# A change to a kernel

A Trainium2 kernel in raw Bass. Each change is traced through the code before it is run; then its result is given, and at the end why.

## The inputs

From the reference program:

~~~python
kernel_name = 'mk_perceiver_d1_seqx_r8_c0bf85'
~~~

The reference program's inputs, by name, type and shape:

~~~text
x: float32 [32, 64, 128]
ctx_1024: float32 [32, 1601, 128]
L0_xattn_Wq: float32 [128, 1024]
L0_xattn_bq: float32 [1024]
L0_xattn_Wk: float32 [128, 1024]
L0_xattn_bk: float32 [1024]
L0_xattn_Wv: float32 [128, 1024]
L0_xattn_bv: float32 [1024]
L0_xattn_Wo: float32 [1024, 128]
L0_xattn_bo: float32 [128]
L0_attn_time_maa_k: float32 [1, 1, 128]
L0_attn_time_maa_v: float32 [1, 1, 128]
L0_attn_time_maa_r: float32 [1, 1, 128]
L0_attn_time_maa_g: float32 [1, 1, 128]
L0_attn_time_decay: float32 [16, 1]
L0_attn_time_faaaa: float32 [16, 1]
L0_attn_Wr: float32 [128, 128]
L0_attn_Wk: float32 [128, 128]
L0_attn_Wv: float32 [128, 128]
L0_attn_Wg: float32 [128, 128]
L0_attn_Wo: float32 [128, 128]
L0_attn_ln_w: float32 [128]
L0_attn_ln_b: float32 [128]
L0_ffn_W_fc: float32 [512, 128]
L0_ffn_ln_w: float32 [512]
L0_ffn_ln_b: float32 [512]
L0_ffn_W_proj: float32 [128, 512]
~~~

## The kernel

This version passes the check below.

~~~python
from contextlib import ExitStack
import numpy as np
import concourse.bass as bass
from concourse import mybir
F32 = mybir.dt.float32
F32R = mybir.dt.float32r
ALU = mybir.AluOpType
ACT = mybir.ActivationFunctionType
X = mybir.AxisListType.X
P = 128
B, T, D = 32, 64, 128
NT = B * T // P
H, DK = 16, 64
HP = H // 2
RH, RN = 16, 8
HG = 4
NGR = RH // HG
FH = 512
NK = FH // P
SCALE = DK ** -0.5
GT = 2
NG = NT // GT
GTOK = GT * P
GB = GTOK // T
LN_EPS = 1e-5
GN_EPS = 1e-5 * 64
GAMMA_EPS = 1e-6
RSQRT_SEED = 0x5F3759DF
NEWTON_STEPS = 3
POINTS = 8
STATS_POINT = 6
LN_X, LN_HIDDEN, LN_RWKV, LN_FFN = range(4)
MASKED = -3.0e38
DECAY_CAP = 1e30
COL_BQ, COL_BK, COL_MAA, COL_GNW, COL_GNB, COL_LNW, COL_LNB, NCOL = 0, 8, 16, 20, 21, 22, 26, 30
C_ID, C_CEN, C_AVG, C_ONES, C_CAUSAL, C_EXP, C_LOWER, C_DIAG, C_HEADM, C_GNEPS, NCONST = (
    0, 128, 256, 384, 512, 576, 640, 704, 768, 772, 773)
def shape_constants():
    c = np.zeros((P, NCONST), np.float32)
    i = np.arange(P)
    t = np.arange(T)
    same = (i[:, None] // RN == i[None, :] // RN).astype(np.float32) / RN
    c[:, C_ID:C_CEN] = np.eye(P)
    c[:, C_CEN:C_AVG] = np.eye(P) - same
    c[:, C_AVG:C_ONES] = same
    c[:, C_ONES:C_CAUSAL] = 1.0 / (FH * D)
    c[:, C_CAUSAL:C_EXP] = np.where(t[None, :] > (i % T)[:, None], MASKED, 0.0)
    c[:, C_EXP:C_LOWER] = np.maximum(t[None, :] - (i % T)[:, None] - 1, 0)
    c[:, C_LOWER:C_DIAG] = t[None, :] > (i % T)[:, None]
    c[:, C_DIAG:C_HEADM] = t[None, :] == (i % T)[:, None]
    c[:, C_GNEPS] = GN_EPS
    c[:, C_HEADM:C_GNEPS] = (i[:, None] // RN) % HG == np.arange(HG)[None, :]
    return c
class Ticket:
    def __init__(self, sem, value):
        self.sem, self.value = sem, value
class Queue:
    def __init__(self, name, new_sem):
        self.name, self.new_sem = name, new_sem
        self.steps, self.sems, self.counts, self.seen = [], {}, {}, {}
    def after(self, *tickets):
        for t in tickets:
            if t is not None and self.seen.get(id(t.sem), 0) < t.value:
                self.seen[id(t.sem)] = t.value
                self.steps.append(("wait", t.sem, t.value))
    def do(self, build, stage=None, by=1):
        if stage is None:
            self.steps.append(("run", build, None, 0))
            return None
        if stage not in self.sems:
            self.sems[stage] = self.new_sem(f"{self.name}_{stage}")
            self.counts[stage] = 0
        self.counts[stage] += by
        self.steps.append(("run", build, self.sems[stage], by))
        return Ticket(self.sems[stage], self.counts[stage])
    def play(self, engine):
        for s in self.steps:
            if s[0] == "wait":
                engine.wait_ge(s[1], s[2])
            else:
                made = s[1](engine)
                if s[2] is not None:
                    made.then_inc(s[2], s[3])
def build_block(nc, x, ctxT, w_q, w_k, w_v, w_o, rows, dec_u, cols, w_rwkv, w_fc, w_proj, consts, out):
    with ExitStack() as stack:
        def sb(name, shape, dt=F32):
            return stack.enter_context(nc.sbuf_tensor(name, shape, dt))
        def new_sem(name):
            return stack.enter_context(nc.semaphore(name))
        pe, act, dve, pool, sp = (Queue(n, new_sem) for n in ("pe", "act", "dve", "pool", "sp"))
        const = sb("const", [P, NCONST])
        col = sb("col", [P, NCOL])
        x_tok = sb("x_tok", [P, NT, D])
        cT = sb("cT", [P, B * T])
        w_raw = sb("w_raw", [P, 3, H * DK])
        w_hi = sb("w_hi", [P, 3, H * DK], F32R)
        w_lo = sb("w_lo", [P, 3, H * DK], F32R)
        wo_sb = sb("wo_sb", [P, HP, D])
        bo_bc = sb("bo_bc", [P, D])
        bv_bc = sb("bv_bc", [P, H * DK])
        decu_bc = sb("decu_bc", [P, 2 * RH])
        wrk = sb("wrk", [P, 5, D])
        wmatT = sb("wmatT", [P, RH, T])
        wfc_raw = sb("wfc_raw", [P, FH])
        wpr_raw = sb("wpr_raw", [P, NK * D])
        wfc_t = sb("wfc_t", [P, FH], F32R)
        wpr_t = sb("wpr_t", [P, NK, D])
        gamma = sb("gamma", [P, 6])
        xT_hi, xT_lo, cT_hi, cT_lo = (sb(n, [P, 2, GTOK], F32R) for n in ("xT_hi", "xT_lo", "cT_hi", "cT_lo"))
        x3_hi, x3_lo = (sb(n, [P, GTOK], F32R) for n in ("x3_hi", "x3_lo"))
        q_sb, k_sb = (sb(n, [P, 2, HP, GTOK]) for n in ("q_sb", "k_sb"))
        v_sb = sb("v_sb", [P, 2, GT, H * DK])
        s_sb, e_sb = (sb(n, [P, 2, HP, 2, T]) for n in ("s_sb", "e_sb"))
        pT_sb, o_sb = (sb(n, [P, 2, HP, P]) for n in ("pT_sb", "o_sb"))
        s_max, s_sum, s_rec = (sb(n, [P, 2, HP, 2]) for n in ("s_max", "s_sum", "s_rec"))
        xn_tok = sb("xn_tok", [P, 3, GT, D])
        xs = sb("xs", [P, 2, GB, T + 1])
        xx = sb("xx", [P, GB, T])
        mixed = sb("mixed", [P, 4, GTOK])
        r_exp = w_raw[:, 0, :].rearrange("p (b m i) -> p b m i", m=HG, i=T)
        attw = w_raw[:, 1:3, :].rearrange("p a n -> p (a n)").rearrange("p (g s n) -> p g s n", g=NGR, s=GT)
        kv_sb = sb("kv_sb", [P, 2, 2, GTOK])
        g_sb = sb("g_sb", [P, 2, GTOK])
        yT, yc, sq, sd, zT = (sb(n, [P, GTOK]) for n in ("yT", "yc", "sq", "sd", "zT"))
        h_tok = sb("h_tok", [P, GT, FH])
        hT = sb("hT", [P, NK, GTOK])
        ln_stat = sb("ln_stat", [P, 4, GT, 6])
        ln_mv = sb("ln_mv", [P, 4, GT, 2])
        ln_var = sb("ln_var", [P, 4, GT])
        ln_half = sb("ln_half", [P, 4, GT], mybir.dt.int32)
        ln_y = sb("ln_y", [P, 4, GT])
        ln_a = sb("ln_a", [P, 4, GT])
        bank = [stack.enter_context(nc.psum_tensor(f"bank{i}", [P, 512], F32)) for i in range(8)]
        bank_read = [None] * 8
        bank_turn = [0]
        def take(n=1):
            got = []
            while len(got) < n:
                i = bank_turn[0] % 8
                bank_turn[0] += 1
                if bank_read[i] != "open":
                    pe.after(bank_read[i])
                    bank_read[i] = "open"
                    got.append(i)
            return got
        ident = const[:, C_ID:C_ID + P]
        centre = const[:, C_CEN:C_CEN + P]
        average = const[:, C_AVG:C_AVG + P]
        flat = lambda v: v.rearrange("p t d -> p (t d)")
        def load(queue, name, dst, src):
            return queue.do(lambda e: e.dma_start(dst, src), f"load_{name}", 16)
        xparts = ((0, 1), (1, 2), (2, 4), (4, NG))
        def load_x(i):
            a, b = xparts[i]
            return load(sp, f"x{i}", flat(x_tok[:, a * GT:b * GT, :]), x[:, a * GTOK:b * GTOK])
        def load_c(i):
            a, b = xparts[i]
            return load(sp, f"ctx{i}", cT[:, a * GTOK:b * GTOK], ctxT[:, a * GTOK:b * GTOK])
        part_of = lambda g: next(i for i, (a, b) in enumerate(xparts) if a <= g < b)
        ld_x, ld_c = [load_x(0)], []
        ld_w = [load(act, "wq", w_raw[:, 0, :], w_q)]
        ld_const = load(sp, "const", const[:, :], consts)
        ld_c.append(load_c(0))
        ld_w.append(load(act, "wk", w_raw[:, 1, :], w_k))
        ld_col = load(act, "col", col[:, :], cols)
        ld_w.append(load(act, "wv", w_raw[:, 2, :], w_v))
        ld_x.append(load_x(1))
        ld_c.append(load_c(1))
        ld_bv = load(sp, "bv", bv_bc[:, :], rows[0:1, 0:H * DK].to_broadcast([P, H * DK]))
        ld_bo = load(sp, "bo", bo_bc[:, :], rows[0:1, H * DK:].to_broadcast([P, D]))
        for i in (2, 3):
            ld_x.append(load_x(i))
            ld_c.append(load_c(i))
        ld_wo = load(sp, "wo", wo_sb[:, :, :].rearrange("p c n -> p (c n)"), w_o)
        ld_decu = load(sp, "decu", decu_bc[:, :], dec_u[0:1, :].to_broadcast([P, 2 * RH]))
        ld_wrk = load(sp, "wrk", wrk[:, :, :].rearrange("p a n -> p (a n)"), w_rwkv)
        ld_fc = load(sp, "fc", wfc_raw[:, :], w_fc)
        ld_proj = load(sp, "proj", wpr_raw[:, :], w_proj)
        def ln_stats(n, tiles, ready):
            dve.after(ready)
            for j, tile in enumerate(tiles):
                s = dve.do(lambda e, j=j, tile=tile: e.bn_stats(ln_stat[:, n, j, :], tile), "ln_stats")
            dve.after(s)
            for j in range(GT):
                s = dve.do(lambda e, j=j: e.bn_aggr(ln_mv[:, n, j, :], ln_stat[:, n, j, :]), "ln_aggr")
            dve.after(s)
            s = dve.do(lambda e: e.tensor_scalar(ln_var[:, n, :], ln_mv[:, n, :, 1], LN_EPS, None, ALU.add), "ln_var")
            dve.after(s)
            s = dve.do(lambda e: e.tensor_scalar(ln_half[:, n, :], ln_var[:, n, :].bitcast(mybir.dt.int32), 1, None,
                                                 ALU.logical_shift_right), "ln_half")
            dve.after(s)
            s = dve.do(lambda e: e.tensor_scalar(ln_y[:, n, :].bitcast(mybir.dt.int32), ln_half[:, n, :], -1.0,
                                                 float(RSQRT_SEED), ALU.mult, ALU.add), "ln_seed")
            rsqrt_asked.append((n, s))
        rsqrt_asked, rsqrt_now, rsqrt_ready = [], [], {}
        def newton(last):
            if not rsqrt_now:
                rsqrt_now.extend(rsqrt_asked)
                rsqrt_asked.clear()
            if not rsqrt_now:
                return
            kinds = sorted(n for n, _ in rsqrt_now)
            some = slice(kinds[0], kinds[-1] + 1)
            assert len(kinds) == some.stop - some.start
            y, v, a = ln_y[:, some, :], ln_var[:, some, :], ln_a[:, some, :]
            pool.after(*(s for _, s in rsqrt_now))
            for step in (lambda e: e.tensor_tensor(a, y, y, ALU.mult),
                         lambda e: e.tensor_tensor(a, a, v, ALU.mult),
                         lambda e: e.tensor_scalar(a, a, -0.5, 1.5, ALU.mult, ALU.add),
                         lambda e: e.tensor_tensor(y, y, a, ALU.mult)):
                s = pool.do(step, "newton")
                pool.after(s)
            if last:
                rsqrt_ready.update({n: s for n in kinds})
                rsqrt_now.clear()
        def ln_apply(n, src, dst, stage):
            dve.after(rsqrt_ready.pop(n))
            for j in range(GT):
                s = dve.do(lambda e, j=j: e.tensor_scalar(dst[:, j, :], src[:, j, :], ln_mv[:, n, j, 0:1],
                                                          ln_y[:, n, j:j + 1], ALU.subtract, ALU.mult), stage)
            return s
        def turn_group(psum, src, ready, stage):
            pe.after(ld_const, ready)
            for j in range(GT):
                mm = pe.do(lambda e, j=j: e.transpose(psum[:, j * P:(j + 1) * P], src[:, j, :], ident),
                           stage if j == GT - 1 else None)
            return mm
        def split(raw, hi, lo, ready):
            act.after(*ready)
            rounded = act.do(lambda e: e.activation(hi, raw, ACT.Copy), "split_hi")
            pool.after(rounded, *ready)
            return pool.do(lambda e: e.tensor_tensor(lo, raw, hi.bitcast(F32), ALU.subtract), "split_lo")
        def split_bank(b, hi, lo, turned, free, stage):
            act.after(turned, free)
            rounded = act.do(lambda e: e.activation(hi, bank[b][:, 0:GTOK], ACT.Copy), stage + "_hi")
            dve.after(rounded, free)
            bank_read[b] = dve.do(lambda e: e.tensor_tensor(lo, bank[b][:, 0:GTOK], hi.bitcast(F32), ALU.subtract),
                                  stage + "_lo")
            return bank_read[b]
        w_split = [None] * 3
        xT_split, c_split, x_bo = [None] * NG, [None] * NG, [None] * NG
        q_proj, v_proj = [None] * NG, [None] * NG
        q_done, k_done, v_done = ([None] * NG for _ in range(3))
        qk_used, v_used = [None] * NG, [None] * NG
        s_mm, s_less, exp_done, p_norm, p_turned, pT_done, pv_mm, o_done, wo_mm, res_done = (
            [None] * NT for _ in range(10))
        before = lambda tickets, i, n: tickets[i - n] if i >= n else None
        def wait_rsqrt():
            for _ in range(1 + NEWTON_STEPS):
                yield
        def prefetch(g):
            tiles = x_tok[:, g * GT:(g + 1) * GT, :]
            ln_stats(LN_X, [tiles[:, j, :] for j in range(GT)], ld_x[part_of(g)])
            yield from wait_rsqrt()
            normed = ln_apply(LN_X, tiles, xn_tok[:, 0, :, :], "ln1")
            sl = slice(g * GTOK, (g + 1) * GTOK)
            c_split[g] = split(cT[:, sl], cT_hi[:, g % 2, :], cT_lo[:, g % 2, :],
                               (ld_c[part_of(g)], before(v_proj, g, 2)))
            pool.after(normed, ld_bo)
            x_bo[g] = pool.do(lambda e: e.tensor_tensor(
                tiles, tiles, bo_bc[:, :].unsqueeze(1).to_broadcast([P, GT, D]), ALU.add), "add_bo")
            yield
            b, = take()
            turned = turn_group(bank[b], xn_tok[:, 0, :, :], normed, "turn_x")
            xT_split[g] = split_bank(b, xT_hi[:, g % 2, :], xT_lo[:, g % 2, :], turned, before(q_proj, g, 2),
                                     "split_x")
            yield
        def project_qk(g, which, c):
            b, = take()
            hi, lo = ((xT_hi, xT_lo), (cT_hi, cT_lo))[which]
            pe.after(w_split[which], (xT_split, c_split)[which][g])
            for j in range(2):
                w = slice((2 * c + j) * P, (2 * c + j + 1) * P)
                o = bank[b][:, j * GTOK:(j + 1) * GTOK]
                pe.do(lambda e, w=w, o=o: e.matmul(o, w_hi[:, which, w], lo[:, g % 2, :], start=True, stop=False))
                pe.do(lambda e, w=w, o=o: e.matmul(o, w_lo[:, which, w], hi[:, g % 2, :], start=False, stop=False))
                mm = pe.do(lambda e, w=w, o=o: e.matmul(o, w_hi[:, which, w], hi[:, g % 2, :], start=False,
                                                        stop=True), "project" if j else None)
            if which == 0:
                q_proj[g] = mm
            dst = (q_sb, k_sb)[which]
            bias = (COL_BQ, COL_BK)[which] + 2 * c
            act.after(mm, ld_col, before(qk_used, g, 2))
            for j in range(2):
                done = act.do(lambda e, j=j: e.activation(
                    dst[:, g % 2, 2 * c + j, :], bank[b][:, j * GTOK:(j + 1) * GTOK], ACT.Identity,
                    bias=col[:, bias + j:bias + j + 1]), "project" if j else None)
            bank_read[b] = (q_done, k_done)[which][g] = done
        def project_v(g, n):
            tt, half = n // 2, n % 2
            b, = take()
            tok = slice(tt * P, (tt + 1) * P)
            w = slice(half * 512, half * 512 + 512)
            pe.after(w_split[2], c_split[g])
            o = bank[b][:, :]
            pe.do(lambda e: e.matmul(o, cT_lo[:, g % 2, tok], w_hi[:, 2, w], start=True, stop=False))
            pe.do(lambda e: e.matmul(o, cT_hi[:, g % 2, tok], w_lo[:, 2, w], start=False, stop=False))
            mm = pe.do(lambda e: e.matmul(o, cT_hi[:, g % 2, tok], w_hi[:, 2, w], start=False, stop=True), "project")
            v_proj[g] = mm
            dve.after(mm, ld_bv, before(v_used, g, 2))
            bank_read[b] = v_done[g] = dve.do(lambda e: e.tensor_tensor(
                v_sb[:, g % 2, tt, w], o, bv_bc[:, w], ALU.add), "project")
        def scores(t):
            g, tt, r = t // GT, t % GT, t % 2
            banks = take(2)
            pe.after(q_done[g], k_done[g])
            for c in range(HP):
                for par, b in ((0, 0), (1, 1), (0, 1), (1, 0)):
                    dk = slice(par * DK, par * DK + DK)
                    tok = slice(tt * P + b * T, tt * P + b * T + T)
                    mm = pe.do(lambda e, c=c, b=b, dk=dk, tok=tok: e.matmul(
                        bank[banks[b]][dk, c * T:(c + 1) * T], q_sb[dk, g % 2, c, tok], k_sb[dk, g % 2, c, tok],
                        start=True, stop=True), "scores" if (c, par, b) == (HP - 1, 1, 0) else None)
            s_mm[t] = qk_used[g] = mm
            dve.after(mm, before(exp_done, t, 2))
            causal = const[:, C_CAUSAL:C_CAUSAL + T].unsqueeze(1).to_broadcast([P, HP, T])
            for b in range(2):
                masked = dve.do(lambda e, b=b: e.tensor_tensor(
                    s_sb[:, r, :, b, :], bank[banks[b]][:, :].rearrange("p (c k) -> p c k", c=HP), causal,
                    ALU.add), "mask")
                bank_read[banks[b]] = masked
            dve.after(masked)
            top = dve.do(lambda e: e.tensor_reduce(s_max[:, r, :, :], s_sb[:, r, :, :, :], X, ALU.max), "max")
            pool.after(top)
            s_less[t] = pool.do(lambda e: e.tensor_tensor(
                s_sb[:, r, :, :, :], s_sb[:, r, :, :, :],
                s_max[:, r, :, :].unsqueeze(3).to_broadcast([P, HP, 2, T]), ALU.subtract), "less_max")
        def exponent(t):
            r = t % 2
            act.after(s_less[t], before(p_turned, t, 2))
            exp_done[t] = act.do(lambda e: e.activation(e_sb[:, r, :, :, :], s_sb[:, r, :, :, :], ACT.Exp,
                                                        scale=SCALE), "exp")
        def normalise(t):
            r = t % 2
            dve.after(exp_done[t])
            total = dve.do(lambda e: e.tensor_reduce(s_sum[:, r, :, :], e_sb[:, r, :, :, :], X, ALU.add), "sum")
            dve.after(total)
            rec = dve.do(lambda e: e.reciprocal(s_rec[:, r, :, :], s_sum[:, r, :, :]), "rec")
            pool.after(rec)
            p_norm[t] = pool.do(lambda e: e.tensor_tensor(
                e_sb[:, r, :, :, :], e_sb[:, r, :, :, :],
                s_rec[:, r, :, :].unsqueeze(3).to_broadcast([P, HP, 2, T]), ALU.mult), "normalise")
        def turn_probs(t):
            r = t % 2
            banks = take(2)
            pe.after(p_norm[t])
            act.after(before(pv_mm, t, 2))
            for c in range(HP):
                b = banks[c // 4]
                mm = pe.do(lambda e, b=b, c=c: e.transpose(
                    bank[b][:, (c % 4) * P:(c % 4 + 1) * P], e_sb[:, r, c, :, :].rearrange("p b k -> p (b k)"),
                    ident), "turn_p" if c % 4 == 3 else None)
                if c % 4 == 3:
                    act.after(mm)
                    bank_read[b] = act.do(lambda e, b=b, c=c: e.activation(
                        pT_sb[:, r, c - 3:c + 1, :].rearrange("p c q -> p (c q)"), bank[b][:, :], ACT.Copy),
                        "turn_p")
            p_turned[t], pT_done[t] = mm, bank_read[b]
        def values(t):
            g, tt, r = t // GT, t % GT, t % 2
            banks = take(2)
            pe.after(pT_done[t], v_done[g])
            for c in range(HP):
                for b, par in ((0, 0), (1, 1), (0, 1), (1, 0)):
                    keys = slice(b * T, b * T + T)
                    h = 2 * c + par
                    mm = pe.do(lambda e, c=c, b=b, par=par, keys=keys, h=h: e.matmul(
                        bank[banks[b]][par * DK:par * DK + DK, c * T:(c + 1) * T],
                        v_sb[keys, g % 2, tt, h * DK:(h + 1) * DK], pT_sb[keys, r, c, par * T:par * T + T],
                        start=True, stop=True), "values" if (c, b, par) == (HP - 1, 1, 0) else None)
            pv_mm[t] = v_used[g] = mm
            act.after(mm, before(wo_mm, t, 2))
            for b in range(2):
                bank_read[banks[b]] = o_done[t] = act.do(lambda e, b=b: e.activation(
                    o_sb[:, r, :, b * T:(b + 1) * T], bank[banks[b]][:, :].rearrange("p (c q) -> p c q", c=HP),
                    ACT.Copy), "values")
        def output(t):
            r = t % 2
            b, = take()
            pe.after(o_done[t], ld_wo)
            for c in range(HP):
                mm = pe.do(lambda e, c=c: e.matmul(bank[b][:, 0:D], o_sb[:, r, c, :], wo_sb[:, c, :],
                                                   start=(c == 0), stop=(c == HP - 1)),
                           "output" if c == HP - 1 else None)
            wo_mm[t] = mm
            dve.after(mm, x_bo[t // GT])
            bank_read[b] = res_done[t] = dve.do(lambda e: e.tensor_tensor(
                x_tok[:, t, :], bank[b][:, 0:D], x_tok[:, t, :], ALU.add), "output")
        decay_ready, fc_ready, proj_ready = [None], [None], [None]
        def build_decay():
            heads = lambda c: const[:, c:c + T].unsqueeze(1).to_broadcast([P, RH, T])
            tmp = w_raw[:, 2, :].rearrange("p (h i) -> p h i", h=RH)
            act.after(ld_decu, ld_const)
            a = act.do(lambda e: e.activation(decu_bc[:, 0:RH], decu_bc[:, 0:RH], ACT.Exp), "decay")
            pool.after(a)
            b = pool.do(lambda e: e.tensor_scalar(decu_bc[:, 0:RH], decu_bc[:, 0:RH], DECAY_CAP, -1.0, ALU.min,
                                                  ALU.mult), "decay")
            yield
            act.after(b)
            for h in range(RH):
                a = act.do(lambda e, h=h: e.activation(wmatT[:, h, :], const[:, C_EXP:C_EXP + T], ACT.Exp,
                                                       scale=decu_bc[:, h:h + 1]), "decay")
            yield
            pool.after(a)
            lower = pool.do(lambda e: e.tensor_tensor(wmatT[:, :, :], wmatT[:, :, :], heads(C_LOWER), ALU.mult),
                            "decay_lower")
            yield
            pool.after(w_split[2])
            diag = pool.do(lambda e: e.tensor_tensor(
                tmp, heads(C_DIAG), decu_bc[:, RH:2 * RH].unsqueeze(2).to_broadcast([P, RH, T]), ALU.mult),
                "decay_diag")
            yield
            pool.after(lower, diag)
            decay_ready[0] = pool.do(lambda e: e.tensor_tensor(wmatT[:, :, :], wmatT[:, :, :], tmp, ALU.add),
                                     "decay_sum")
            yield
        def build_ternary(raw, dst, ready, g, result, name):
            scratch = w_raw[:, 2, 0:FH]
            act.after(ready, decay_ready[0], fc_ready[0])
            total = act.do(lambda e: e.activation(scratch, raw, ACT.Abs, accum_out=gamma[:, g:g + 1]), name + "_abs")
            yield
            b, = take()
            pe.after(total, ld_const)
            mean = pe.do(lambda e: e.matmul(bank[b][:, 0:1], const[:, C_ONES:C_ONES + P], gamma[:, g:g + 1],
                                            start=True, stop=True), name + "_mean")
            dve.after(mean)
            up = dve.do(lambda e: e.tensor_scalar(gamma[:, g + 1:g + 2], bank[b][:, 0:1], GAMMA_EPS, 0.5, ALU.add,
                                                  ALU.mult), name + "_thr")
            down = dve.do(lambda e: e.tensor_scalar(gamma[:, g + 2:g + 3], bank[b][:, 0:1], GAMMA_EPS, -0.5,
                                                    ALU.add, ALU.mult), name + "_thr")
            bank_read[b] = down
            dve.after(up, down)
            below = dve.do(lambda e: e.tensor_scalar(scratch, raw, gamma[:, g + 2:g + 3], None, ALU.is_lt),
                           name + "_below")
            dve.after(below)
            result[0] = dve.do(lambda e: e.scalar_tensor_tensor(
                out=dst, in0=raw, scalar=gamma[:, g + 1:g + 2], in1=scratch, op0=ALU.is_gt, op1=ALU.subtract),
                name + "_ternary")
            yield
        def set_up():
            pool.do(lambda e: e.memset(xs[:, :, :, 0:1], 0.0), "zero")
            yield from build_decay()
            yield from build_ternary(wfc_raw[:, :], wfc_t[:, :], ld_fc, 0, fc_ready, "fc")
            yield from build_ternary(wpr_raw[:, :], wpr_t[:, :, :].rearrange("p k n -> p (k n)"), ld_proj, 3,
                                     proj_ready, "proj")
        proj2_mm, att_mm, y_mm, z_mm, fc_mm, turned_h, ffn_mm, xs_mixed = ([None] * NG for _ in range(8))
        stored = []
        def later_stages(g):
            prev = lambda tickets: before(tickets, g, 1)
            tiles = x_tok[:, g * GT:(g + 1) * GT, :]
            ln_stats(LN_RWKV, [tiles[:, j, :] for j in range(GT)], res_done[g * GT + GT - 1])
            yield from wait_rsqrt()
            normed = ln_apply(LN_RWKV, tiles, xn_tok[:, 1, :, :], "ln2")
            yield
            b, = take()
            turned = turn_group(bank[b], xn_tok[:, 1, :, :], normed, "turn_x2")
            now = xs[:, g % 2, :, 1:]
            act.after(turned, before(xs_mixed, g, 2))
            shifted = bank_read[b] = act.do(lambda e: e.activation(
                now, bank[b][:, 0:GTOK].rearrange("p (b t) -> p b t", t=T), ACT.Copy), "xs")
            pool.after(shifted, prev(xs_mixed))
            diff = pool.do(lambda e: e.tensor_tensor(xx[:, :, :], xs[:, g % 2, :, 0:T], now, ALU.subtract), "xx")
            yield
            dve.after(diff, ld_col, prev(proj2_mm))
            for m in range(4):
                mixing = xs_mixed[g] = dve.do(lambda e, m=m: e.scalar_tensor_tensor(
                    out=mixed[:, m, :].rearrange("p (b t) -> p b t", t=T), in0=xx[:, :, :],
                    scalar=col[:, COL_MAA + m:COL_MAA + m + 1], in1=now, op0=ALU.mult, op1=ALU.add), "mix")
            yield
            kv, rg = take(2)
            pe.after(mixing, ld_wrk)
            pe.do(lambda e: e.matmul(bank[kv][:, 0:GTOK], wrk[:, 1, :], mixed[:, 0, :], start=True, stop=True))
            for j in range(GT):
                mm = pe.do(lambda e, j=j: e.matmul(
                    bank[kv][:, GTOK + j * D:GTOK + (j + 1) * D], mixed[:, 1, j * P:(j + 1) * P], wrk[:, 2, :],
                    start=True, stop=True), "rwkv" if j == GT - 1 else None)
            dve.after(mm, before(y_mm, g, 2))
            kv_done = bank_read[kv] = dve.do(lambda e: e.tensor_copy(
                kv_sb[:, g % 2, :, :].rearrange("p a n -> p (a n)"), bank[kv][:, :]), "kv")
            pe.do(lambda e: e.matmul(bank[rg][:, 0:GTOK], wrk[:, 0, :], mixed[:, 2, :], start=True, stop=True))
            mm = pe.do(lambda e: e.matmul(bank[rg][:, GTOK:2 * GTOK], wrk[:, 3, :], mixed[:, 3, :], start=True,
                                          stop=True), "rwkv")
            proj2_mm[g] = mm
            act.after(mm, prev(att_mm), *w_split)
            for m in range(HG):
                r_done = act.do(lambda e, m=m: e.activation(
                    r_exp[:, :, m, :], bank[rg][:, 0:GTOK].rearrange("p (b i) -> p b i", i=T), ACT.Copy,
                    scale=const[:, C_HEADM + m:C_HEADM + m + 1]), "r")
            act.after(before(z_mm, g, 2))
            gate = bank_read[rg] = act.do(lambda e: e.activation(g_sb[:, g % 2, :], bank[rg][:, GTOK:2 * GTOK],
                                                                 ACT.Gelu), "gate")
            kT, v_tok = kv_sb[:, g % 2, 0, :], kv_sb[:, g % 2, 1, :]
            yield
            banks = take(NGR)
            pe.after(r_done, kv_done)
            for tt in range(GT):
                for par in range(2):
                    for n in range(NGR):
                        ch, seq = slice(32 * n, 32 * n + 32), 2 * tt + par
                        mm = pe.do(lambda e, tt=tt, par=par, seq=seq, n=n, ch=ch: e.matmul(
                            bank[banks[n]][par * T:par * T + T, tt * HG * T:(tt + 1) * HG * T],
                            kT[ch, seq * T:(seq + 1) * T], r_exp[ch, seq, :, :], start=True, stop=True,
                            tile_position=(32 * n, par * T)),
                            "attend" if (tt, par, n) == (GT - 1, 1, NGR - 1) else None)
                if tt == 0:
                    yield
            att_mm[g] = mm
            dve.after(mm, decay_ready[0], proj_ready[0], prev(y_mm))
            for n in range(NGR):
                decayed = bank_read[banks[n]] = dve.do(lambda e, n=n: e.tensor_tensor(
                    attw[:, n, :, :], bank[banks[n]][:, :].rearrange("p (s n) -> p s n", s=GT),
                    wmatT[:, HG * n:HG * n + HG, :].rearrange("p h i -> p (h i)").unsqueeze(1)
                    .to_broadcast([P, GT, HG * T]), ALU.mult), "decayed")
            yield
            banks_y = take(2)
            pe.after(decayed)
            for tt in range(GT):
                for n in range(NGR):
                    for par in range(2):
                        mm = pe.do(lambda e, tt=tt, par=par, n=n: e.matmul(
                            bank[banks_y[par]][32 * n:32 * n + 32, tt * HG * T:(tt + 1) * HG * T],
                            v_tok[par * T:par * T + T, tt * D + 32 * n:tt * D + 32 * n + 32],
                            attw[par * T:par * T + T, n, tt, :], start=True, stop=True,
                            tile_position=(par * T, 32 * n)),
                            "mix_values" if (tt, n, par) == (GT - 1, NGR - 1, 1) else None)
                if tt == 0:
                    yield
            y_mm[g] = mm
            y_view = yT[:, :].rearrange("p (t b i) -> p t b i", t=GT, b=2)
            last = [mm, mm]
            for m in range(HG):
                for par in range(2):
                    src = bank[banks_y[par]][:, :].rearrange("p (t m i) -> p t m i", t=GT, m=HG)[:, :, m, :]
                    dst = y_view[:, :, par, :]
                    mask = const[:, C_HEADM + m:C_HEADM + m + 1]
                    dve.after(last[par])
                    if m == 0:
                        last[par] = dve.do(lambda e, src=src, dst=dst, mask=mask: e.tensor_scalar(
                            dst, src, mask, None, ALU.mult), "own_head")
                    else:
                        last[par] = dve.do(lambda e, src=src, dst=dst, mask=mask: e.scalar_tensor_tensor(
                            out=dst, in0=src, scalar=mask, in1=dst, op0=ALU.mult, op1=ALU.add), "own_head")
            bank_read[banks_y[0]], bank_read[banks_y[1]] = last
            yield
            b1, = take()
            pe.after(*last)
            mm = pe.do(lambda e: e.matmul(bank[b1][:, 0:GTOK], centre, yT[:, :], start=True, stop=True), "centre")
            act.after(mm, prev(z_mm))
            squared = act.do(lambda e: e.activation(sq[:, :], bank[b1][:, 0:GTOK], ACT.Square), "square")
            centred = bank_read[b1] = act.do(lambda e: e.activation(yc[:, :], bank[b1][:, 0:GTOK], ACT.Copy),
                                             "centred")
            yield
            b2, = take()
            pe.after(squared)
            mm = pe.do(lambda e: e.matmul(bank[b2][:, 0:GTOK], average, sq[:, :], start=True, stop=True), "variance")
            act.after(mm)
            root = bank_read[b2] = act.do(lambda e: e.activation(
                sd[:, :], bank[b2][:, 0:GTOK], ACT.Sqrt, bias=const[:, C_GNEPS:C_GNEPS + 1]), "gn_sqrt")
            yield
            dve.after(root)
            s = dve.do(lambda e: e.reciprocal(sd[:, :], sd[:, :]), "gn_rec")
            dve.after(s, centred)
            s = dve.do(lambda e: e.tensor_tensor(yc[:, :], yc[:, :], sd[:, :], ALU.mult), "gn")
            dve.after(s)
            s = dve.do(lambda e: e.tensor_scalar(yc[:, :], yc[:, :], col[:, COL_GNW:COL_GNW + 1],
                                                 col[:, COL_GNB:COL_GNB + 1], ALU.mult, ALU.add), "gn_affine")
            dve.after(s, gate)
            gated = dve.do(lambda e: e.tensor_tensor(zT[:, :], yc[:, :], g_sb[:, g % 2, :], ALU.mult), "gated")
            yield
            b3, = take()
            pe.after(gated)
            for j in range(GT):
                mm = pe.do(lambda e, j=j: e.matmul(bank[b3][:, j * D:(j + 1) * D], zT[:, j * P:(j + 1) * P],
                                                   wrk[:, 4, :], start=True, stop=True),
                           "rwkv_out" if j == GT - 1 else None)
            z_mm[g] = mm
            dve.after(mm)
            res2 = bank_read[b3] = dve.do(lambda e: e.tensor_tensor(flat(tiles), flat(tiles), bank[b3][:, 0:GTOK],
                                                                    ALU.add), "rwkv_res")
            yield
            ln_stats(LN_FFN, [tiles[:, j, :] for j in range(GT)], res2)
            yield from wait_rsqrt()
            normed3 = ln_apply(LN_FFN, tiles, xn_tok[:, 2, :, :], "ln3")
            yield
            b4, = take()
            turned3 = turn_group(bank[b4], xn_tok[:, 2, :, :], normed3, "turn_x3")
            x3_split = split_bank(b4, x3_hi[:, :], x3_lo[:, :], turned3, prev(fc_mm), "split_x3")
            yield
            yield
            banks_h = take(GT)
            pe.after(x3_split, fc_ready[0])
            act.after(prev(turned_h))
            for j in range(GT):
                tok = slice(j * P, (j + 1) * P)
                o = bank[banks_h[j]][:, :]
                pe.do(lambda e, o=o, tok=tok: e.matmul(o, x3_lo[:, tok], wfc_t[:, :], start=True, stop=False))
                mm = pe.do(lambda e, o=o, tok=tok: e.matmul(o, x3_hi[:, tok], wfc_t[:, :], start=False, stop=True),
                           "fc")
                act.after(mm)
                gelu = bank_read[banks_h[j]] = act.do(lambda e, j=j, o=o: e.activation(h_tok[:, j, :], o, ACT.Gelu),
                                                      "gelu")
            fc_mm[g] = mm
            yield
            ln_stats(LN_HIDDEN, [h_tok[:, j, :] for j in range(GT)], gelu)
            yield from wait_rsqrt()
            normed4 = ln_apply(LN_HIDDEN, h_tok, h_tok, "ln4")
            yield
            pe.after(normed4)
            for half in range(2):
                b5, = take()
                for kk in range(2):
                    for j in range(GT):
                        k = 2 * half + kk
                        mm = pe.do(lambda e, j=j, k=k, kk=kk, b5=b5: e.transpose(
                            bank[b5][:, kk * GTOK + j * P:kk * GTOK + (j + 1) * P],
                            h_tok[:, j, k * P:(k + 1) * P], ident), "turn_h" if (kk, j) == (1, GT - 1) else None)
                act.after(mm, prev(ffn_mm))
                for kk in range(2):
                    k = 2 * half + kk
                    hT_done = bank_read[b5] = act.do(lambda e, k=k, kk=kk, b5=b5: e.activation(
                        hT[:, k, :], bank[b5][:, kk * GTOK:(kk + 1) * GTOK], ACT.Identity,
                        bias=col[:, COL_LNB + k:COL_LNB + k + 1], scale=col[:, COL_LNW + k:COL_LNW + k + 1]),
                        "affine_h")
            turned_h[g] = mm
            yield
            b6, = take()
            pe.after(hT_done, proj_ready[0])
            for j in range(GT):
                for k in range(NK):
                    mm = pe.do(lambda e, j=j, k=k: e.matmul(
                        bank[b6][:, j * D:(j + 1) * D], hT[:, k, j * P:(j + 1) * P], wpr_t[:, k, :],
                        start=(k == 0), stop=(k == NK - 1)), "ffn_out" if (j, k) == (GT - 1, NK - 1) else None)
            ffn_mm[g] = mm
            dve.after(mm)
            done = bank_read[b6] = dve.do(lambda e: e.tensor_tensor(flat(tiles), flat(tiles), bank[b6][:, 0:GTOK],
                                                                    ALU.add), "ffn_res")
            sp.after(done)
            stored.append(sp.do(lambda e: e.dma_start(out[:, g * GTOK:(g + 1) * GTOK], flat(tiles)),
                                f"store{g}", 16))
            yield
        jobs = []
        for g in range(NG):
            jobs += [lambda g=g, c=c: project_qk(g, 0, c) for c in range(HP // 2)]
            jobs += [lambda g=g, c=c: project_qk(g, 1, c) for c in range(HP // 2)]
            jobs += [lambda g=g, n=n: project_v(g, n) for n in range(2 * GT)]
        def run_jobs(n):
            for _ in range(min(n, len(jobs))):
                jobs.pop(0)()
        chains = []
        points = [0]
        def point(before_steps=(), after_steps=()):
            now = points[0] % POINTS
            since = (now - STATS_POINT) % POINTS
            if 1 <= since <= NEWTON_STEPS:
                newton(since == NEWTON_STEPS)
            for action in before_steps:
                action()
            for chain in list(chains):
                if next(chain, "over") == "over":
                    chains.remove(chain)
            for action in after_steps:
                action()
            points[0] += 1
        def slot(actions, start=()):
            for i in range(POINTS):
                if i == STATS_POINT:
                    chains.extend(start)
                point(*((actions.get(i, ()), ()) if i != POINTS - 1 else ((), actions.get(i, ()))))
        def split_w(i):
            w_split[i] = split(w_raw[:, i, :], w_hi[:, i, :], w_lo[:, i, :], (ld_w[i],))
        go = lambda f, *a: (lambda: f(*a))
        points[0] = STATS_POINT
        chains.append(prefetch(0))
        point()
        point()
        slot({0: [go(split_w, 0)], 4: [go(split_w, 1)], 5: [go(split_w, 2)]}, [prefetch(1)])
        slot({0: [go(run_jobs, 2)], 1: [go(run_jobs, 2)], 2: [go(run_jobs, 2)], 3: [go(run_jobs, 2)],
              4: [go(scores, 0)], 5: [go(run_jobs, 1), go(exponent, 0)], 6: [go(run_jobs, 2), go(normalise, 0)],
              7: [go(run_jobs, 1), go(scores, 1)]}, [prefetch(2), set_up()])
        slot({0: [go(run_jobs, 2)], 1: [go(run_jobs, 2)], 2: [go(run_jobs, 2)]})
        for t in range(NT):
            g = t // GT
            jobs_at = {2: 1, 3: 1, 4: 1, 6: 1, 7: 2} if t % GT == 0 else {0: 2, 1: 2, 3: 1, 4: 1}
            actions = {i: [go(run_jobs, jobs_at.get(i, 0))] for i in range(POINTS)}
            actions[0].insert(0, go(turn_probs, t))
            if t + 1 < NT:
                actions[1].append(go(exponent, t + 1))
                actions[2].append(go(normalise, t + 1))
            actions[2].insert(0, go(values, t))
            actions[5].append(go(output, t))
            if t + 2 < NT:
                actions[7].append(go(scores, t + 2))
            start = []
            if t % GT == 0 and g + 3 < NG:
                start.append(prefetch(g + 3))
            if t % GT == GT - 1:
                start.append(later_stages(g))
            slot(actions, start)
        while chains:
            slot({})
        sp.after(*stored)
        block = stack.enter_context(nc.Block())
        block.tensor(pe.play)
        block.scalar(act.play)
        block.vector(dve.play)
        block.gpsimd(pool.play)
        block.sync(sp.play)
def kernel(**inputs):
    import concourse.bacc as bacc
    from concourse.bass_utils import run_bass_kernel_spmd
    a = {k: np.asarray(v) for k, v in inputs.items()}
    n = lambda k: a["L0_" + k]
    lines = lambda m: np.ascontiguousarray(m)
    x = lines(a["x"].reshape(NT, P, D).transpose(1, 0, 2).reshape(P, NT * D))
    ctxT = lines(a["ctx_1024"][:, :T, :].reshape(B * T, D).T)
    chunks = lambda m, k: lines(m.reshape(k, P, -1).transpose(1, 0, 2).reshape(P, -1))
    cols = lines(np.concatenate(
        [n("xattn_bq").reshape(HP, P), n("xattn_bk").reshape(HP, P)]
        + [n("attn_time_maa_" + m).reshape(1, D) for m in "kvrg"]
        + [n("attn_ln_w").reshape(1, D), n("attn_ln_b").reshape(1, D),
           n("ffn_ln_w").reshape(NK, P), n("ffn_ln_b").reshape(NK, P)]).T)
    feeds = {
        "x": x, "ctxT": ctxT, "w_q": n("xattn_Wq"), "w_k": n("xattn_Wk"), "w_v": n("xattn_Wv"),
        "w_o": chunks(n("xattn_Wo"), HP),
        "rows": lines(np.concatenate([n("xattn_bv"), n("xattn_bo")])[None]),
        "dec_u": lines(np.concatenate([n("attn_time_decay").reshape(-1), n("attn_time_faaaa").reshape(-1)])[None]),
        "cols": cols,
        "w_rwkv": lines(np.concatenate([n("attn_W" + m).T for m in "rkvgo"], axis=1)),
        "w_fc": lines(n("ffn_W_fc").T), "w_proj": chunks(n("ffn_W_proj").T, NK),
        "consts": shape_constants(),
    }
    nc = bacc.Bacc("TRN2", target_bir_lowering=False, num_devices=1)
    arrays, args = {}, []
    for name, v in feeds.items():
        v = lines(v)
        arrays[f"in_{name}"] = v
        args.append(nc.dram_tensor(f"in_{name}", v.shape, mybir.dt.from_np(v.dtype), kind="ExternalInput").ap())
    args.append(nc.dram_tensor("out_tok", (P, NT * D), F32, kind="ExternalOutput").ap())
    build_block(nc, *args)
    r = run_bass_kernel_spmd(nc, [arrays], core_ids=[0])
    got = r.results[0]["out_tok"]
    return lines(got.reshape(P, NT, D).transpose(1, 0, 2).reshape(B, T, D))
~~~

## The check

Each version is built for the chip and then run in the instruction-level simulator with its race detector on. The run must end, and the outputs must be finite and agree with the reference within bounds. A version can fail by a data race, a semaphore race, a deadlock, NaN or inf, wrong values, a read of memory that it has not written, or a refusal by the build. The simulator fills memory that was never written with NaN and refuses most reads of bytes that still belong to an earlier tile. The race detector takes semaphore waits and drains, with what follows from them, as order. Queue order serves between TensorE's matmuls and transposes, except in the row-tile case below; on another engine it does not order a compute instruction's write after an earlier compute instruction's read, whatever the distance. It also counts as data races, when nothing orders them, two engines on one PSUM bank and 32-partition quadrant, reads included; two matmuls from different row tiles of one tiling mode into one bank and quadrant; and two Pool instructions in which different Q7 cores both read or both write the same 16 partitions, the cores being counted from each operand's start partition. A wait on an engine's compute instruction covers its earlier compute instructions. Most reads of SBUF or PSUM bytes last written under another tensor's name are refused, padding included.

## Change 1, to the kernel above

~~~diff
--- before.py
+++ after.py
@@ -491,27 +491,25 @@
                                                                  ACT.Gelu), "gate")
             kT, v_tok = kv_sb[:, g % 2, 0, :], kv_sb[:, g % 2, 1, :]
             yield
-            banks = take(NGR)
             pe.after(r_done, kv_done)
+            dve.after(decay_ready[0], proj_ready[0], prev(y_mm))
             for tt in range(GT):
+                banks = take(2)
                 for par in range(2):
-                    for n in range(NGR):
+                    for n in (0, 2, 1, 3):
                         ch, seq = slice(32 * n, 32 * n + 32), 2 * tt + par
-                        mm = pe.do(lambda e, tt=tt, par=par, seq=seq, n=n, ch=ch: e.matmul(
-                            bank[banks[n]][par * T:par * T + T, tt * HG * T:(tt + 1) * HG * T],
+                        mm = pe.do(lambda e, tt=tt, par=par, seq=seq, n=n, ch=ch, banks=banks: e.matmul(
+                            bank[banks[n // 2]][par * T:par * T + T, (n % 2) * HG * T:(n % 2 + 1) * HG * T],
                             kT[ch, seq * T:(seq + 1) * T], r_exp[ch, seq, :, :], start=True, stop=True,
-                            tile_position=(32 * n, par * T)),
-                            "attend" if (tt, par, n) == (GT - 1, 1, NGR - 1) else None)
-                if tt == 0:
-                    yield
+                            tile_position=(32 * n, par * T)), "attend" if (par, n) == (1, 3) else None)
+                dve.after(mm)
+                for i in range(2):
+                    decayed = bank_read[banks[i]] = dve.do(lambda e, i=i, tt=tt, banks=banks: e.tensor_tensor(
+                        attw[:, 2 * i:2 * i + 2, tt, :], bank[banks[i]][:, :].rearrange("p (n m) -> p n m", n=2),
+                        wmatT[:, 2 * HG * i:2 * HG * (i + 1), :].rearrange("p (n h) i -> p n (h i)", n=2),
+                        ALU.mult), "decayed")
+                yield
             att_mm[g] = mm
-            dve.after(mm, decay_ready[0], proj_ready[0], prev(y_mm))
-            for n in range(NGR):
-                decayed = bank_read[banks[n]] = dve.do(lambda e, n=n: e.tensor_tensor(
-                    attw[:, n, :, :], bank[banks[n]][:, :].rearrange("p (s n) -> p s n", s=GT),
-                    wmatT[:, HG * n:HG * n + HG, :].rearrange("p h i -> p (h i)").unsqueeze(1)
-                    .to_broadcast([P, GT, HG * T]), ALU.mult), "decayed")
-            yield
             banks_y = take(2)
             pe.after(decayed)
             for tt in range(GT):
~~~

### Trace

1. The diff, in order, all in the attend stage of `later_stages`.
- `banks = take(NGR)` is removed: the four banks per group go.
- `dve.after(decay_ready[0], proj_ready[0], prev(y_mm))` moves ahead of the `tt` loop.
- `banks = take(2)` is added inside the `tt` loop.
- The order of `n` becomes (0, 2, 1, 3). The output becomes `bank[banks[n // 2]]`, partitions `par*64..+64`, columns `(n % 2)*256..+256`. The operands and `tile_position=(32 * n, par * T)` are unchanged.
- The `pe_attend` increment sits on `(par, n) == (1, 3)`, so it fires twice a group.
- `dve.after(mm)` and two `decayed` multiplies per `tt` write `attw[:, 2i:2i+2, tt, :]`, and a `yield` follows each `tt`.
- The old `dve.after`, the four `decayed` multiplies and the last `yield` are removed.

2. Yield count. Old code: one yield at `tt == 0` and one after the multiplies, 2 in all. New code: one per `tt`, GT = 2, also 2. The chain reaches `ln_stats(LN_FFN, ...)` and `wait_rsqrt` at the same points, so the `newton` assert and `rsqrt_ready.pop` see the same schedule.

3. Tickets at trace time. `dve.after(decay_ready[0], proj_ready[0], ...)` is now traced one point earlier. Could either ticket still be None, so that the wait is silently dropped? `set_up()` starts at point 6 of the second opening slot. It has 5 yields in `build_decay` and 2 + 2 in `build_ternary`, 9 points, so it ends at point 6 of the third opening slot. `later_stages(0)` starts at point 6 of slot t = 1, two slots later. Both tickets exist, and the waits are emitted.

4. Bank taking. For `tt = 0`, `take(2)` marks two banks "open" and makes `pe` wait on their last readers. `bank_read[banks[i]] = dve.do(...)` replaces "open" before the yield. For `tt = 1`, `take(2)` hands out two banks again, with `pe.after(bank_read[i])` on each. If the rotation returns a bank of `tt = 0`, the wait is on that bank's `decayed` ticket. Both lambdas bind `banks=banks`, so the rebinding on the second trip does not reach the first trip's instructions. No bank stays open over a yield here, where the old code held four.

5. Shapes and values of the multiply. `attw` is `w_raw[:, 1:3, :]`, 2048 elements, viewed as g = 4, s = 2, n = 256.
- `attw[:, 2i:2i+2, tt, :]` is [128, 2, 256] with a step of 512.
- The bank view `p (n m) -> p n m`, n = 2, is [128, 2, 256].
- `wmatT[:, 8i:8i+8, :]` as `p (n h) i -> p n (h i)` is [128, 2, 256]. Row j holds heads 8i + 4j to 8i + 4j + 3, which is 4n to 4n + 3 for n = 2i + j, as in the old `wmatT[:, HG * n:HG * n + HG, :]`.
- Group n lands in bank n // 2, column half n % 2, which is i and j.
- Partitions 0-127 and columns 0-511 of each bank are written before the read.
- One PSUM input and one SBUF input in float32 is a legal VectorE operand set.

The indexing agrees with the old result.

6. Accumulation bits. Every matmul has `start=True, stop=True`. A later start clears bits over its bank and quadrants but leaves the data, and nothing accumulates afterwards. The values written by n = 0 survive the start of n = 1.

7. Waits that went with the removed block.
- `mm`: now `dve.after(mm)` per `tt`, on `pe_attend` values 2g + 1 and 2g + 2. The ticket is the last matmul issued. The Trainium skill, "TensorE: Matmul & The Clock Gate", states that matmuls start and end in program order, so it covers the seven before it.
- `prev(y_mm)`: still precedes the first write of `attw`, guarding the previous group's `mix_values` reads. Its matmuls are already in the `pe` queue, so no cycle arises.
- `proj_ready[0]`: guards the `scratch` use of `w_raw[:, 2, 0:FH]`, still ahead of the write.
- `pe.after(decayed)` takes the last of the four multiplies, value 4g + 4 on `dve_decayed`, which by the check's rule covers the earlier three.
- `att_mm[g] = mm` is the last matmul of `tt = 1`, guarding `r_exp` for `act.after(mm, prev(att_mm), *w_split)`.

All of the old waits reappear.

8. The matmuls by hand, g = 0, `tt = 0`, banks A = `banks[0]` and B = `banks[1]`. The contraction is 32 rows, `ch = slice(32 * n, 32 * n + 32)`, so n is the row tile.

| par | n | row tile | bank | partitions | columns |
|---|---|---|---|---|---|
| 0 | 0 | 0 | A | 0-63 | 0-255 |
| 0 | 2 | 64 | B | 0-63 | 0-255 |
| 0 | 1 | 32 | A | 0-63 | 256-511 |
| 0 | 3 | 96 | B | 0-63 | 256-511 |
| 1 | 0 | 0 | A | 64-127 | 0-255 |
| 1 | 2 | 64 | B | 64-127 | 0-255 |
| 1 | 1 | 32 | A | 64-127 | 256-511 |
| 1 | 3 | 96 | B | 64-127 | 256-511 |

The same table holds for `tt = 1` and for the last group, g = 7, with other bank numbers.

9. Do two row tiles write one bank and quadrant? In the old code `bank[banks[n]]` gave each row tile its own bank. Now row tile 0 (n = 0) and row tile 32 (n = 1) both write bank A, quadrants 0 and 1, in the same 32 by 64 tiling mode. Row tiles 64 and 96 do the same in bank B. For `par = 1` both pairs repeat in quadrants 2 and 3. Disjoint columns do not separate them. The Trainium skill, "PSUM — Partial Sum Buffer", states that a different address in the same bank and quadrant still collides, and that different row tiles may not access one bank at once unless software synchronises them.

10. Does anything order n = 0 before n = 1? Between them the `pe` queue holds only the n = 2 matmul. The stage argument is None for every matmul except `(par, n) == (1, 3)`, so n = 0 increments nothing. `pe.after` is called only in `take(2)` and `pe.after(r_done, kv_done)`, both before the first matmul. No drain is issued. What remains is queue order, which the check does not accept across row tiles. Program-order completion from step 7 does not prevent overlap, since tiles in different row groups run concurrently, a few nanoseconds apart at the start. The interleaved order (0, 2, 1, 3) puts one instruction between the pair and no semaphore. The pair is unordered.

11. Remaining places. SBUF allocation is unchanged and no semaphore name is added. `pe_attend` and `dve_decayed` each have one incrementing engine, with counts kept by `Queue.do`. The VectorE reads of banks A and B follow `dve.after(mm)`, and no other engine touches those banks until the next `take`.

12. Weighing. Shapes, values, tickets and the yield schedule all hold, and no build refusal appears in the printed lines. One fault stands: matmuls from row tiles 0 and 32 write bank A, quadrants 0 and 1, with no wait between them, and likewise row tiles 64 and 96 in bank B. It is present on every schedule, first at the third attend matmul of group 0. The forecast is a data race reported as a PSUM bank conflict between row tiles.

Verdict before the run: it fails with a data race (chance of passing: 3 in 100).

### Result

The version failed with a data race.

~~~text
PsumBankConflict: PSUM bank conflict (core 0): PE WRITE(bank2) and the earlier PE WRITE(bank2) both use PSUM bank 2, partitions 0-31, and nothing orders them: the earlier instruction is PE instruction #464 and engine PE is only synchronized with PE instructions through #460. PSUM collision: two Tensor Engine matmuls from different row tiles (stationary operands at SBUF partitions 0 and 32, tiling mode 32x64) write the same PSUM bank quadrant (partitions 0-63 and 0-63) without ordering. The PE array runs different row tiles of one tiling mode concurrently; on trn2 this is NRT error 1004 (PSUM_COLLISION) at 4 or more fp32 columns per matmul and silently wrong sums at 1-2 columns.
Prior Instruction I-587 :  PE Matmult wait:S[act_project]>=24 out=[dt.float32@bank2_set:[[512, 64], [1, 256]]] in=[dt.float32@w_raw_set:[[3072, 32], [1, 256]], dt.float32@kv_sb_set:[[1024, 32], [1, 64]]] start_tensor_calc=True stop_tensor_calc=True tile_size=(32, 64) tile_position=(0, 0) 
Current Instruction I-589 :  PE Matmult out=[dt.float32@bank2_set+256:[[512, 64], [1, 256]]] in=[dt.float32@w_raw_set+98304:[[3072, 32], [1, 256]], dt.float32@kv_sb_set+32768:[[1024, 32], [1, 64]]] start_tensor_calc=True stop_tensor_calc=True tile_size=(32, 64) tile_position=(32, 0) 
~~~

## Trying a fix

Steps 9 and 10 found this fault. Prior I-587, instruction #464 at tile_position (0, 0), is n = 0; current I-589 at (32, 0) is n = 1. Both write bank2, and PE is synchronized with itself only through #460. The row tiles need a completion wait between them.

~~~diff
--- before.py
+++ after.py
@@ -496,11 +496,13 @@
             for tt in range(GT):
                 banks = take(2)
-                for par in range(2):
-                    for n in (0, 2, 1, 3):
+                for half, par in ((0, 0), (0, 1), (1, 0), (1, 1)):
+                    if (half, par) == (1, 0):
+                        pe.after(mm)
+                    for n in (half, half + 2):
                         ch, seq = slice(32 * n, 32 * n + 32), 2 * tt + par
                         mm = pe.do(lambda e, tt=tt, par=par, seq=seq, n=n, ch=ch, banks=banks: e.matmul(
                             bank[banks[n // 2]][par * T:par * T + T, (n % 2) * HG * T:(n % 2 + 1) * HG * T],
                             kT[ch, seq * T:(seq + 1) * T], r_exp[ch, seq, :, :], start=True, stop=True,
-                            tile_position=(32 * n, par * T)), "attend" if (par, n) == (1, 3) else None)
+                            tile_position=(32 * n, par * T)), "attend" if par == 1 and n >= 2 else None)
                 dve.after(mm)
                 for i in range(2):
~~~

For each tt, n = 0 and 2 fill the left halves for both par values. PE then waits on that last matmul before n = 1 and 3 write the right halves, so every shared quadrant is ordered. Within each half the two row tiles use separate banks. The attend count becomes four per group, and each ticket is issued before its wait, so no deadlock should arise. The remaining risk is a hidden fault in the moved multiplies or bank rotation. Chance of passing: 93 in 100.

The patched version passed the check.

The passed run bears out that the wait removes the reported conflict and that values still agree; it was not run on a chip. The patch cures the fault: row tiles 32 and 96 write only after 0 and 64 have completed. Two banks per `tt` and the early multiplies stay. Given up are the order (0, 2, 1, 3) and any overlap between those two pairs. The same wait covers bank B, and the code shows no other place to mend.

## Why change 1 failed

The rule comes from the Trainium skill, "PSUM — Partial Sum Buffer": different row tiles may not access one bank at once unless software synchronises them, and disjoint columns still collide. Before the change, `banks = take(NGR)` and `bank[banks[n]]` protected these lines by giving each row tile its own bank.

A chip would be harmed too: the same page records error 1004 at four or more fp32 columns per matmul, and these write 256.

The trace in hindsight. The forecast was right. Steps 9 and 10 decided it, and both hold. The twin conflict of row tiles 64 and 96 in bank B is not reported; in the patched version the one `pe.after(mm)` per `tt` orders that pair as well. The failing run already showed that the build accepts the changed kernel, which bears out step 2 as far as the `newton` assert and `rsqrt_ready.pop` go. The value agreement of steps 5 and 6 was first compared in the run of the patched version, which keeps the new bank layout and multiplies, and it held.

To carry over. When a change packs the outputs of row-tiled matmuls into fewer PSUM banks, list row tile, bank and quadrant for each matmul. Two row tiles of one tiling mode on one bank and quadrant need separate banks or quadrants, or a semaphore wait or drain between them, because disjoint columns and an instruction in between do not order them.
